# A change to a kernel

A Trainium2 kernel in raw Bass. Each change is traced through the code before it is run; then its result is given, and at the end why.

## The inputs

From the reference program:

~~~python
kernel_name = 'mk_seq_postln_d1_jaxref_r8_b89e8e'
~~~

The reference program's inputs, by name, type and shape:

~~~text
L0_attn_x: float32 [2, 1024, 128]
L0_attn_W_Iq: float32 [128, 128]
L0_attn_W_Ik: float32 [128, 128]
L0_attn_W_Iw: float32 [128, 4]
L0_attn_gate_bias: float32 [4]
L0_attn_head_bias: float32 [16]
L0_attn_W_q: float32 [128, 128]
L0_attn_W_k: float32 [128, 128]
L0_attn_W_v: float32 [128, 128]
L0_attn_W_gv: float32 [128, 128]
L0_attn_W_go: float32 [128, 128]
L0_attn_W_o: float32 [128, 128]
L0_attn_variance_ema: float32 []
L0_ffn_router_w: float32 [128, 14]
L0_ffn_w1: float32 [14, 128, 256]
L0_ffn_b1: float32 [14, 256]
L0_ffn_w2: float32 [14, 256, 128]
L0_ffn_b2: float32 [14, 128]
~~~

## The kernel

This version passes the check below. Parts that the changes do not touch are left out, as marked.

~~~python
import math
from contextlib import ExitStack, contextmanager
import numpy as np
import concourse.bass as bass
from concourse import mybir
ALU = mybir.AluOpType
ACT = mybir.ActivationFunctionType
AX = mybir.AxisListType
F32 = mybir.dt.float32
BF16 = mybir.dt.bfloat16
U32 = mybir.dt.uint32
FP8 = mybir.dt.float8e4
B, T, C = 2, 1024, 128
H, HD = 16, 8
IH, DI = 4, 32
HG = H // IH
SINK = 4
K_BASE, K_MIN, K_MAX = 64, 32, 128
E, F = 14, 256
P = 128
TILES = T // P
N = B * TILES
EPS = 1e-5
LOGIT_MIN, LOGIT_MAX = -85.0, 3e38
TAKEN = -2e38
SINK_KEY = 2.0
DROP = -2.0 ** 100
FUTURE = -1e30
MASK_RING, Q_RING, P_RING = 3, 3, 4
PAIRS = [(0, 0), (0, 1), (1, 0), (1, 1), (0, 2), (2, 0)]
ROWS = HD * len(PAIRS)
SHIFT_ROWS = 3
def heads_at_once(i):
    return HG if i < 2 else 2 if i < 4 else 1
def schedule(rounds):
    select = {n if n <= TILES else n + 1: n for n in range(N)}
    score = {n + 1 if n < TILES else n + 2: n for n in range(N)}
    weigh = {t + 1: n for t, n in score.items()}
    end = {t + 2: n for t, n in score.items()}
    ahead = {t - 1: n for t, n in select.items()}
    steps = [("project", 0), ("rotate", 0), ("index", 0), ("gates", 0), ("gate_values", 0),
             ("stack", 0), ("logits", 0, 0), ("logits", 0, 1), ("exp", 0, 0), ("exp", 0, 1)]
    masked = None
    for t in range(max(end) + 1):
        weighed = []
        if t in weigh:
            n = weigh[t]
            weighed = [(n, g, j) for g in range(IH) for j in range(n % TILES + 1)]
        side = {}
        if t in end:
            side[1] = [("normalise", end[t])]
            side[3] = [("turn", end[t])]
            side[5] = [("mix", end[t])]
            side[8] = [("layernorm", end[t])]
        if t in ahead and t >= 0:
            n = ahead[t]
            side.setdefault(0, []).append(("project", n))
            side.setdefault(2, []).append(("rotate", n))
            side.setdefault(4, []).append(("index", n))
            side.setdefault(6, []).append(("gates", n))
            side.setdefault(7, []).append(("gate_values", n))
        if t in select and t and select[t] not in (TILES, TILES + 1):
            steps.append(("stack", select[t]))
        done, last = 0, None
        for g in range(IH):
            u = None
            if t in select:
                u = IH * select[t] + g + 1
            elif t in ahead and g == IH - 1:
                u = IH * ahead[t]
            if u is not None and (not 2 <= u < IH * N or t + 1 not in select and g == IH - 1 and t in select):
                u = None
            group = (select[t], g) if t in select else None
            if masked:
                steps += [("side", *masked, 0), ("side", *masked, 1)]
            if group:
                steps += [("values_of", *group, 0), ("values_of", *group, 1)]
            if u is not None:
                steps.append(("logits", *divmod(u, IH)))
            for r in range(HG):
                at = IH * g + r
                if t in score:
                    per = HG // heads_at_once(score[t] % TILES)
                    if r % (HG // per) == 0:
                        steps.append(("scores", score[t], g, r // (HG // per)))
                quarter = range(rounds * r // HG, rounds * (r + 1) // HG)
                for q in quarter:
                    if group:
                        steps.append(("peak", *group, q))
                    if q == quarter[0] and masked:
                        if r:
                            steps.append(("drop", *masked, r - 1))
                        if r:
                            steps.append(("tie", *masked, r))
                    if group:
                        steps.append(("strike", *group, q) if q < rounds - 1 else ("edge", *group))
                    if q == quarter[0] and masked and not r:
                        steps.append(("tie", *masked, r))
                    if q == quarter[0] and masked:
                        steps.append(("count", *masked, r))
                if masked and r in (1, 2):
                    steps.append(("side", *masked, r + 1))
                if r == 1 and u is not None:
                    steps.append(("exp", *divmod(u, IH)))
                    if u % IH == IH - 1:
                        steps.append(("limits", u // IH))
                if group and r in (1, 2):
                    steps.append(("values_of", *group, r + 1))
                if r == HG - 1:
                    if masked:
                        steps.append(("drop", *masked, r))
                    if group:
                        steps.append(("need", *group))
                    masked = group
                steps += side.get(at, [])
                upto = len(weighed) * (at + 1) // 16
                for step in weighed[done:upto]:
                    steps.append(("weights", *step))
                    if last:
                        steps.append(("values", *last))
                    last = step
                done = upto
        if last:
            steps.append(("values", *last))
            if last[0] == TILES - 1:
                steps += [("stack", TILES), ("stack", TILES + 1)]
        if t in score:
            steps.append(("shift", score[t]))
    return steps
def build(nc, a, out):
    ctx = ExitStack()
    with ctx:
        def sb(name, shape, dt=F32):
            return ctx.enter_context(nc.sbuf_tensor(name, shape, dt))
        def pb(name, shape, dt=F32):
            return ctx.enter_context(nc.psum_tensor(name, shape, dt))
        def sem(name):
            return ctx.enter_context(nc.semaphore(name))
        ident = sb("ident", [P, P])
        ident_b = sb("ident_b", [P, P], BF16)
# ... lines 141 to 145 left out
        GW = 3 * P + IH
# ... lines 147 to 160 left out
        rest = sb("rest", [P, 2 * P])
        parts = sb("parts", [P, 2, 3, 2 * P], BF16)
        q_idx = sb("q_idx", [P, 2, P])
        k_idx = sb("k_idx", [P, B, T])
        gates = sb("gates", [P, 4, 2 * P + IH])
        values = sb("values", [P, N, H, HD + 1])
        k_rows = sb("k_rows", [P, H, T], BF16)
        k_stack = k_rows[0:ROWS + SHIFT_ROWS, :, :]
        q_stack = sb("q_stack", [ROWS + SHIFT_ROWS, Q_RING, H, P], BF16)
        keys = sb("keys", [P, 2, T])
        soft = sb("soft", [P, 2, T])
        left = sb("left", [P, T])
        V_RING, SIDE_RING = 4, 2
        scored = sb("scored", [P, V_RING, T])
        top = sb("top", [P, K_MAX])
        side = sb("side", [P, SIDE_RING, T], BF16)
        ties = sb("ties", [P, SIDE_RING, T], BF16)
        zero = sb("zero", [P, 1], BF16)
        top_scored = sb("top_scored", [P, HG, K_MAX])
        above = sb("above", [P, HG, K_MAX])
        top_gated = above[:, 0, :]
        edge_value = sb("edge_value", [P, HG])
        places = sb("places", [P, HG])
        masks = sb("masks", [P, MASK_RING * H, T], FP8)
        indexer_gate = sb("indexer_gate", [P, N, IH])
        head_gate = sb("head_gate", [P, H])
        soft_sum, soft_spread, neg_mean = (sb(x, [P, N * IH]) for x in ("soft_sum", "soft_spread", "neg_mean"))
        variance_ema = sb("variance_ema", [P, 1])
        spread = sb("spread", [P, 3, IH])
# ... lines 190 to 197 left out
        shift_rest = sb("shift_rest", [P, H])
        shift = sb("shift", [P, 2, 3, H], BF16)
        shiftT = sb("shiftT", [3 * H, 2, P], BF16)
        probs = sb("probs", [P, P_RING, HG, P])
# ... lines 202 to 216 left out
        QT = 4
        x1T = keys[:, 0, :].rearrange("p (a t) -> p a t", a=2)
        carved = [0]
        def carve(*shape):
            at, size = carved[0], math.prod(shape)
            carved[0] += size
            part = left[:, at:at + size]
            return part.rearrange("p (t e) -> p t e", e=shape[1]) if len(shape) == 2 else part
        route, route_e, other = carve(QT, 16), carve(QT, E), carve(QT, E)
        best, best_at = carve(QT, 8), carve(QT, 8).bitcast(U32)
# ... lines 227 to 235 left out
        EXACT_STEPS = 8 + 1 + 31 * 17 + 1 + 2 + 8 + 1 + 6 + 1 + 25 + 1 + 25 + 5 + 1
# ... lines 237 to 264 left out
        def where_needed(eng, general):
            if general:
                with eng.If(eng.value_load(needed[0:1, 0:1], min_val=0, max_val=1) > 0):
                    yield
            else:
                yield
        def attention(general):
            tag = "_general" if general else ""
            ROUNDS = (K_MAX if general else K_MIN) // 8
# ... lines 274 to 276 left out
            idx_made, idx_copied = sem("idx_made" + tag), sem("idx_copied" + tag)
            gates_made, gates_tanh, gates_ready, values_made = (
                sem("gates_made" + tag), sem("gates_tanh" + tag), sem("gates_ready" + tag), sem("values_made" + tag))
            rope_loaded = [sem(f"rope_loaded{r}" + tag) for r in range(2)]
            stacked = [sem(f"stacked{r}" + tag) for r in range(2)]
            STACK = 16 * 2 * len(PAIRS)
            means_made, spread_made = sem("means_made" + tag), sem("spread_made" + tag)
            clamped, keys_step, keys_scored = sem("clamped" + tag), sem("keys_step" + tag), sem("keys_scored" + tag)
            logits_made, logits_copied, exp_made, keys_made, tanh_made = (
                sem("logits_made" + tag), sem("logits_copied" + tag), sem("exp_made" + tag), sem("keys_made" + tag), sem("tanh_made" + tag))
            top_step, mask_made = sem("top_step" + tag), sem("mask_made" + tag)
            edge_step, sides_made, tie_step = sem("edge_step" + tag), sem("sides_made" + tag), sem("tie_step" + tag)
            EDGE = 8 if general else 5
            EDGE_FOUND = 5 if general else 2
            scores_made, scores_used = sem("scores_made" + tag), sem("scores_used" + tag)
            shift_split, shift_turned, shift_copied = (
                sem("shift_split" + tag), sem("shift_turned" + tag), sem("shift_copied" + tag))
            shift_loaded = [sem(f"shift_loaded{r}" + tag) for r in range(2)]
            w_made, probs_made, values_done = sem("w_made" + tag), sem("probs_made" + tag), sem("values_done" + tag)
            att_used, att_gated, att_turned, att_copied, mixed = (
                sem("att_used" + tag), sem("att_gated" + tag), sem("att_turned" + tag), sem("att_copied" + tag), sem("mixed" + tag))
            norm_step, norm_stats, norm_root, norm_done = (
                sem("norm_step" + tag), sem("norm_stats" + tag), sem("norm_root" + tag), sem("norm_done" + tag))
            first_step = [0]
            for n in range(N):
                first_step.append(first_step[-1] + IH * (n % TILES + 1))
            def step_of(n, g, j):
                return first_step[n] + g * (n % TILES + 1) + j
# ... lines 305 to 307 left out
            def piece_of(n, g, k):
                return first_piece[n] + g * (HG // heads_at_once(n % TILES)) + k
            steps = schedule(ROUNDS)
            attention_stage = ExitStack()
            block = attention_stage.enter_context(nc.Block())
            WEIGHTS = 16 * 15
            @block.sync
            def _(sp):
                def load_rope(n):
                    i = n % TILES
                    if n >= 2:
                        sp.wait_ge(rot_used, 2 * (n - 1))
                    sp.dma_start(rope[:, n % 2, :, :], a["rope"][:, i, :, :]).then_inc(rope_loaded[n % 2], 16)
                def stack(n):
                    b, i = divmod(n, TILES)
                    sp.wait_ge(rot_parts, 6 * (n + 1))
                    if n >= Q_RING:
                        sp.wait_ge(values_done, first_step[max(n - Q_RING + 1, b * TILES)])
                    for row, (qp, kp) in enumerate(PAIRS):
                        rows = slice(HD * row, HD * (row + 1))
                        sp.dma_start(q_stack[rows, n % Q_RING, :, :],
                                     parts[:, n % 2, qp, 0:P]).then_inc(stacked[n % 2], 16)
                        sp.dma_start(k_stack[rows, :, i * P:(i + 1) * P],
                                     parts[:, n % 2, kp, P:2 * P]).then_inc(stacked[n % 2], 16)
                def shift_rows(n):
                    sp.wait_ge(shift_copied, n + 1)
                    sp.dma_start(q_stack[ROWS:ROWS + SHIFT_ROWS, n % Q_RING, :, :],
                                 shiftT[:, n % 2, :]).then_inc(shift_loaded[n % 2], 16)
                with where_needed(sp, general):
# ... lines 337 to 346 left out
                    for step, *w in steps:
                        if step == "project":
                            load_rope(*w)
                        elif step == "stack":
                            stack(*w)
                        elif step == "shift":
                            shift_rows(*w)
            @block.tensor
            def _(pe):
                misc_free = [None]
                def take_misc(sem_, value):
                    if misc_free[0]:
                        pe.wait_ge(*misc_free[0])
                    misc_free[0] = (sem_, value)
                def project(n):
                    take_misc(xT_copied, n + 1)
                    if n == 0:
                        pe.wait_ge(x_loaded, 16)
                    nc.tensor.transpose(p_misc[:, 0:P], x1[:, n, :], ident[:]).then_inc(xT_made, 1)
                def rotate(n):
                    take_misc(rot_used, 2 * (n + 1))
                    for m in range(4):
                        last = nc.tensor.matmul(p_misc[:, m * P:(m + 1) * P], w_rot[:, m * P:(m + 1) * P],
                                                xT[:, n % 2, :], start=True, stop=True)
                    last.then_inc(rot_made, 1)
                def index(n):
                    take_misc(idx_copied, 2 * (n + 1))
                    for m in range(2):
                        last = nc.tensor.matmul(p_misc[:, m * P:(m + 1) * P], w_idx[:, m * P:(m + 1) * P],
                                                xT[:, n % 2, :], start=True, stop=True)
                    last.then_inc(idx_made, 1)
                def gate_products(n):
                    take_misc(values_made, n + 1)
                    nc.tensor.matmul(p_misc[:, 0:GW], xT[:, n % 2, :], w_gate[:, :],
                                     start=True, stop=True).then_inc(gates_made, 1)
# ... lines 382 to 395 left out
                def scores(n, g, k):
# ... lines 397 to 399 left out
                    if k == 0:
                        pe.wait_ge(stacked[n % 2], STACK * (n // 2 + 1))
                        pe.wait_ge(mask_made, H * n + HG * (g + 1))
                    piece = piece_of(n, g, k)
                    if piece:
                        pe.wait_ge(scores_used, piece)
                    for hh in range(at_once):
                        h = HG * g + at_once * k + hh
                        at = hh * (length if i < 2 else 512)
                        for c in range(0, length, 512):
                            d = min(512, length - c)
                            nc.tensor.matmul(p_max[:, at + c:at + c + d], q_stack[0:ROWS, n % Q_RING, h, :],
                                             k_stack[0:ROWS, h, c:c + d], start=True, stop=False)
                            last = nc.tensor.matmul(p_max[:, at + c:at + c + d], drop_b[:, :],
                                                    masks[:, (n % MASK_RING) * H + h, c:c + d],
                                                    start=False, stop=True)
                    last.then_inc(scores_made, 1)
                def shift_rows(n):
                    take_misc(shift_copied, n + 1)
                    pe.wait_ge(shift_split, 5 * (n + 1))
                    nc.tensor.transpose(p_misc_b[0:3 * H, 0:P], shift[:, n % 2, :, :].rearrange("p a h -> p (a h)"),
                                        ident_b[:, :]).then_inc(shift_turned, 1)
                def weights(n, g, j):
                    b, i = divmod(n, TILES)
                    q = step_of(n, g, j)
                    if g == 0 and j == 0:
                        pe.wait_ge(shift_loaded[n % 2], 16 * (n // 2 + 1))
                    if q >= 2:
                        pe.wait_ge(probs_made, q - 1)
                    bank = p_w[q % 2]
                    blk = slice(j * P, (j + 1) * P)
                    for hh in range(HG):
                        h = HG * g + hh
                        nc.tensor.matmul(bank[:, hh * P:(hh + 1) * P], masks[:, (n % MASK_RING) * H + h, blk],
                                         drop_b[:, :], start=True, stop=False)
                        last = nc.tensor.matmul(bank[:, hh * P:(hh + 1) * P], k_stack[:, h, blk],
                                                q_stack[:, n % Q_RING, h, :], start=False, stop=True)
                    last.then_inc(w_made, 1)
                def weigh_values(n, g, j):
                    b, i = divmod(n, TILES)
                    q = step_of(n, g, j)
                    if g == 0 and j == 0:
                        pe.wait_ge(values_made, n + 1)
                        if n:
                            pe.wait_ge(att_used, 2 * n)
                    pe.wait_ge(probs_made, q + 1)
                    for hh in range(HG):
                        h = HG * g + hh
                        last = nc.tensor.matmul(p_val[:, h * (HD + 1):(h + 1) * (HD + 1)],
                                                probs[:, q % P_RING, hh, :], values[:, b * TILES + j, h, :],
                                                start=g == 0 and j == 0 and hh == 0,
                                                stop=g == IH - 1 and j == i and hh == HG - 1,
                                                skip_group_check=True)
                    last.then_inc(values_done, 1)
                def turn(n):
                    take_misc(att_copied, n + 1)
                    pe.wait_ge(att_gated, n + 1)
                    nc.tensor.transpose(p_misc[:, 0:P], attg[:, :], ident[:, :]).then_inc(att_turned, 1)
                def mix(n):
                    take_misc(norm_step, 4 * n + 1)
                    nc.tensor.matmul(p_misc[:, 0:C], attT[:, :], w_o[:, :], start=True, stop=True).then_inc(mixed, 1)
                pe.wait_ge(const_made, 1)
                pe.wait_ge(loaded, WEIGHTS)
                run = {"project": project, "rotate": rotate, "index": index, "gates": gate_products, "logits": logits,
                       "scores": scores, "shift": shift_rows, "weights": weights, "values": weigh_values, "turn": turn,
                       "mix": mix}
                with where_needed(pe, general):
# ... lines 467 to 470 left out
            def _(act):
                def project(n):
                    act.wait_ge(xT_made, n + 1)
                    nc.scalar.copy(xT[:, n % 2, :], p_misc[:, 0:P]).then_inc(xT_copied, 1)
                def index(n):
                    b, i = divmod(n, TILES)
                    act.wait_ge(idx_made, n + 1)
                    nc.scalar.copy(q_idx[:, n % 2, :], p_misc[:, 0:P]).then_inc(idx_copied, 1)
                    nc.scalar.copy(k_idx[:, b, i * P:(i + 1) * P], p_misc[:, P:2 * P]).then_inc(idx_copied, 1)
                def gate_tanh(n):
                    act.wait_ge(gates_made, n + 1)
                    if n >= 4:
                        act.wait_ge(att_gated, n - 3)
                    nc.scalar.activation(gates[:, n % 4, :], p_misc[:, P:GW], ACT.Tanh, scale=0.5).then_inc(gates_tanh, 1)
                def logits(n, g):
                    length = (n % TILES + 1) * P
                    u = IH * n + g
                    act.wait_ge(logits_made, u + 1)
                    if u >= 2:
                        act.wait_ge(keys_scored, HG * (u - 1))
                    nc.scalar.copy(keys[:, u % 2, 0:length], p_log[:, 0:length]).then_inc(logits_copied, 1)
                    nc.scalar.activation(soft[:, u % 2, 0:length], p_log[:, 0:length], ACT.Tanh, scale=0.5,
                                         bias=half_bias[:, g:g + 1], accum_out=soft_sum[:, u:u + 1]).then_inc(tanh_made, 1)
                def exponentials(n, g):
                    length = (n % TILES + 1) * P
                    u = IH * n + g
                    act.wait_ge(clamped, u + 1)
                    nc.scalar.activation(keys[:, u % 2, 0:length], keys[:, u % 2, 0:length], ACT.Exp, scale=-1.0,
                                         bias=minus_bias[:, g:g + 1]).then_inc(exp_made, 1)
                    if not general:
                        act.wait_ge(means_made, u + 1)
                        nc.scalar.activation(soft[:, u % 2, 0:length], soft[:, u % 2, 0:length], ACT.Square,
                                             bias=neg_mean[:, u:u + 1],
                                             accum_out=soft_spread[:, u:u + 1]).then_inc(spread_made, 1)
                def side_of_edge(n, g, hh):
                    length = (n % TILES + 1) * P
                    u = IH * n + g
                    m = HG * u + hh
                    if hh == 0:
                        act.wait_ge(edge_step, EDGE * u + EDGE_FOUND)
                    act.wait_ge(keys_scored, m + 1)
                    if m >= SIDE_RING:
                        act.wait_ge(mask_made, m - SIDE_RING + 1)
                    edge = edge_value[:, hh:hh + 1] if general else top_scored[:, hh, K_MIN - 1:K_MIN]
                    nc.scalar.activation(side[:, m % SIDE_RING, 0:length], scored[:, m % V_RING, 0:length], ACT.Sign,
                                         scale=-1.0, bias=edge).then_inc(sides_made, 1)
                def shift_rows(n):
                    act.wait_ge(shift_turned, n + 1)
                    if n >= 2:
                        act.wait_ge(shift_loaded[n % 2], 16 * (n // 2))
                    nc.scalar.copy(shiftT[:, n % 2, :], p_misc_b[0:3 * H, 0:P]).then_inc(shift_copied, 1)
                def weights(n, g, j):
                    q = step_of(n, g, j)
                    act.wait_ge(w_made, q + 1)
                    if q >= P_RING:
                        act.wait_ge(values_done, q - P_RING + 1)
                    nc.scalar.activation(probs[:, q % P_RING, :, :], p_w[q % 2][:, :].rearrange("p (h t) -> p h t", h=HG),
                                         ACT.Exp, scale=1.0 / math.sqrt(HD)).then_inc(probs_made, 1)
                def turn(n):
                    act.wait_ge(att_turned, n + 1)
                    nc.scalar.copy(attT[:, :], p_misc[:, 0:P]).then_inc(att_copied, 1)
                act.wait_ge(const_made, 3)
                run = {"project": project, "index": index, "gates": gate_tanh, "logits": logits, "exp": exponentials,
                       "side": side_of_edge, "shift": shift_rows, "weights": weights, "turn": turn}
                with where_needed(act, general):
                    for step, *w in steps:
                        if step in run:
                            run[step](*w)
            @block.gpsimd
            def _(pool):
# ... lines 541 to 556 left out
                def gate_half(n):
                    pool.wait_ge(gates_tanh, n + 1)
                    nc.gpsimd.tensor_scalar(gates[:, n % 4, :], gates[:, n % 4, :], 0.5, 0.5,
                                            op0=ALU.mult, op1=ALU.add).then_inc(gates_ready, 1)
                def logits(n, g):
                    length = (n % TILES + 1) * P
                    u = IH * n + g
                    k = keys[:, u % 2, 0:length]
                    pool.wait_ge(logits_copied, u + 1)
                    nc.gpsimd.tensor_scalar(k, k, LOGIT_MAX, LOGIT_MIN, op0=ALU.min, op1=ALU.max).then_inc(clamped, 1)
                    if not general:
                        pool.wait_ge(tanh_made, u + 1)
                        nc.gpsimd.tensor_scalar(neg_mean[:, u:u + 1], soft_sum[:, u:u + 1], -1.0 / T, (T - length) / T,
                                                op0=ALU.mult, op1=ALU.add).then_inc(means_made, 1)
                def exponentials(n, g):
                    length = (n % TILES + 1) * P
                    u = IH * n + g
                    k = keys[:, u % 2, 0:length]
                    pool.wait_ge(exp_made, u + 1)
                    nc.gpsimd.tensor_scalar(k, k, 1.0, -1.0, op0=ALU.add, op1=ALU.mult).then_inc(keys_step, 1)
                    pool.wait_ge(keys_step, 2 * u + 1)
                    nc.gpsimd.tensor_scalar(k, k, 2.0, 1.0, op0=ALU.add, op1=ALU.mult).then_inc(keys_step, 1)
                    pool.wait_ge(keys_step, 2 * u + 2)
                    nc.gpsimd.memset(keys[:, u % 2, 0:SINK], SINK_KEY).then_inc(keys_made, 1)
                def find_spread(n):
# ... lines 582 to 589 left out
                    def link(ins):
                        ins.then_inc(limits_step, 1)
                        count[0] += 1
                        pool.wait_ge(limits_step, count[0])
                    if n == 0:
                        count[0] = 0
                        link(nc.gpsimd.tensor_scalar(spread[:, 0, 0:1], variance_ema[:, :], 1e-6, 3e38,
                                                     op0=ALU.max, op1=ALU.min))
                        link(nc.gpsimd.tensor_tensor(spread[:, 1, 0:1], spread[:, 0, 0:1], minus_one[:, :], ALU.pow))
                        link(nc.gpsimd.tensor_tensor(head_share[:, :], head_gate[:, :], head_gate[:, :], ALU.mult))
# ... lines 600 to 608 left out
                    link(nc.gpsimd.tensor_tensor(
                        limits[:, H * n:H * (n + 1)].rearrange("p (g h) -> p g h", g=IH),
                        head_share[:, :].rearrange("p (g h) -> p g h", g=IH),
                        s2.unsqueeze(2).to_broadcast([P, IH, HG]), ALU.mult))
                def score_keys(n, g, hh):
                    length = (n % TILES + 1) * P
                    m = H * n + HG * g + hh
                    if m == 0:
                        pool.wait_ge(exact_step, EXACT_STEPS)
                    if hh == 0:
                        pool.wait_ge(keys_made, IH * n + g + 1)
                    if m >= V_RING:
                        pool.wait_ge(sides_made, m - V_RING + 1)
                    nc.gpsimd.tensor_scalar(scored[:, m % V_RING, 0:length], keys[:, (IH * n + g) % 2, 0:length],
                                            indexer_gate[:, n, g:g + 1], head_gate[:, HG * g + hh:HG * g + hh + 1],
                                            op0=ALU.mult, op1=ALU.mult).then_inc(keys_scored, 1)
                def shift_rows(n):
                    pool.wait_ge(scores_used, first_piece[n + 1])
                    if n >= 2:
                        pool.wait_ge(shift_turned, n - 1)
                    s = shift[:, n % 2, :, :]
                    m = neg_max[:, n % 2, :]
                    base = 5 * n
                    nc.gpsimd.tensor_copy(s[:, 0, :], m).then_inc(shift_split, 1)
                    pool.wait_ge(shift_split, base + 1)
                    nc.gpsimd.tensor_tensor(shift_rest[:, :], m, s[:, 0, :], ALU.subtract).then_inc(shift_split, 1)
                    pool.wait_ge(shift_split, base + 2)
                    nc.gpsimd.tensor_copy(s[:, 1, :], shift_rest[:, :]).then_inc(shift_split, 1)
                    pool.wait_ge(shift_split, base + 3)
                    nc.gpsimd.tensor_tensor(shift_rest[:, :], shift_rest[:, :], s[:, 1, :], ALU.subtract).then_inc(shift_split, 1)
                    pool.wait_ge(shift_split, base + 4)
                    nc.gpsimd.tensor_copy(s[:, 2, :], shift_rest[:, :]).then_inc(shift_split, 1)
                def normalise(n):
                    pool.wait_ge(att_used, 2 * (n + 1))
                    nc.gpsimd.tensor_tensor(attg[:, :], att[:, :], gates[:, n % 4, P:2 * P], ALU.mult).then_inc(att_gated, 1)
                def layernorm(n):
                    pool.wait_ge(norm_step, 4 * n + 4)
                    nc.gpsimd.tensor_tensor(rstd[:, :], veps[:, :], half[:, 0:1], ALU.pow).then_inc(norm_root, 1)
# ... lines 647 to 656 left out
                    nc.gpsimd.memset(zero[:, :], 0.0).then_inc(norm_stats, 1)
                    nc.gpsimd.memset(minus_one[:, :], -1.0).then_inc(norm_stats, 1)
                    nc.gpsimd.memset(values[:, :, :, :], 1.0).then_inc(norm_stats, 1)
                    pool.wait_ge(norm_stats, 8)
                    nc.gpsimd.tensor_copy(ident_b[:, :], ident[:, :]).then_inc(const_made, 1)
                    nc.gpsimd.tensor_scalar(drop_b[:, :], ident[:, :], DROP, 0.0, op0=ALU.mult, op1=ALU.add).then_inc(norm_stats, 1)
                    nc.gpsimd.tensor_scalar(future_1[:, :], future[:, :], 1.0 / FUTURE, 0.0, op0=ALU.mult, op1=ALU.add).then_inc(norm_stats, 1)
                    pool.wait_ge(norm_stats, 10)
                    pool.wait_ge(loaded, WEIGHTS)
                    nc.gpsimd.tensor_scalar(half_bias[:, :], gate_bias[:, :], 0.5, 0.0, op0=ALU.mult, op1=ALU.add).then_inc(const_made, 1)
                    nc.gpsimd.tensor_scalar(minus_bias[:, :], gate_bias[:, :], -1.0, 0.0, op0=ALU.mult, op1=ALU.add).then_inc(const_made, 1)
                run = {"rotate": rotate, "gates": gate_half, "logits": logits, "exp": exponentials, "values_of": score_keys, "limits": find_spread,
                       "shift": shift_rows, "normalise": normalise, "layernorm": layernorm}
                with where_needed(pool, general):
                    for step, *w in steps:
                        if step in run:
                            run[step](*w)
            @block.vector
            def _(dve):
                tie_count = [0]
                def rotate(n):
                    dve.wait_ge(rot_made, n + 1)
                    dve.wait_ge(rope_loaded[n % 2], 16 * (n // 2 + 1))
                    if n:
                        dve.wait_ge(rot_parts, 6 * (n - 1) + 1)
                    for m in range(2):
                        nc.vector.tensor_tensor(
                            turned[:, m, :].rearrange("p (a t) -> p a t", a=2),
                            p_misc[:, 2 * m * P:2 * (m + 1) * P].rearrange("p (a t) -> p a t", a=2),
                            rope[:, n % 2, m, :].unsqueeze(1).to_broadcast([P, 2, P]),
                            ALU.mult).then_inc(rot_used, 1)
                def gate_values(n):
                    dve.wait_ge(gates_ready, n + 1)
                    nc.vector.tensor_tensor(values[:, n, :, 0:HD],
                                            p_misc[:, 0:P].rearrange("p (h d) -> p h d", h=H),
                                            gates[:, n % 4, 0:P].rearrange("p (h d) -> p h d", h=H),
                                            ALU.mult).then_inc(values_made, 1)
                TOP = 2 * ROUNDS - 1
                def peak(n, g, r):
                    length = (n % TILES + 1) * P
                    u = IH * n + g
                    if r == 0:
                        dve.wait_ge(keys_made, u + 1)
                        if u:
                            dve.wait_ge(edge_step, EDGE * (u - 1) + 1)
                    else:
                        dve.wait_ge(top_step, TOP * u + 2 * r)
                    nc.vector.max(top[:, 8 * r:8 * r + 8],
                                  left[:, 0:length] if r else keys[:, u % 2, 0:length]).then_inc(top_step, 1)
                def strike(n, g, r):
                    length = (n % TILES + 1) * P
                    u = IH * n + g
                    dve.wait_ge(top_step, TOP * u + 2 * r + 1)
                    nc.vector.match_replace(left[:, 0:length], top[:, 8 * r:8 * r + 8],
                                            left[:, 0:length] if r else keys[:, u % 2, 0:length],
                                            TAKEN).then_inc(top_step, 1)
                def edge(n, g):
                    u = IH * n + g
                    K = 8 * ROUNDS
                    heads = slice(HG * g, HG * (g + 1))
                    ts = top_scored[:, :, 0:K]
                    dve.wait_ge(top_step, TOP * (u + 1))
                    nc.vector.tensor_scalar(top_gated[:, 0:K], top[:, 0:K], indexer_gate[:, n, g:g + 1], None,
                                            op0=ALU.mult).then_inc(edge_step, 1)
# ... lines 721 to 737 left out
                def need(n, g):
                    u = IH * n + g
                    K = 8 * ROUNDS
# ... lines 741 to 743 left out
                    nc.vector.tensor_tensor(above[:, :, 0:K], top_scored[:, :, 0:K], edges.to_broadcast([P, HG, K]),
                                            ALU.is_gt).then_inc(edge_step, 1)
                    dve.wait_ge(edge_step, found + 1)
                    nc.vector.tensor_reduce(places[:, :], above[:, :, 0:K], AX.X, ALU.add).then_inc(edge_step, 1)
                    dve.wait_ge(edge_step, found + 2)
                    if general:
                        nc.vector.scalar_tensor_tensor(places[:, :], limits[:, H * n + HG * g:H * n + HG * (g + 1)], 1.0,
                                                       places[:, :], ALU.mult, ALU.subtract).then_inc(edge_step, 1)
                    else:
                        nc.vector.tensor_scalar(places[:, :], places[:, :], -1.0, float(K_MIN),
                                                op0=ALU.mult, op1=ALU.add).then_inc(edge_step, 1)
                def tie(n, g, hh):
                    length = (n % TILES + 1) * P
                    m = H * n + HG * g + hh
                    dve.wait_ge(sides_made, m + 1)
                    if m >= SIDE_RING:
                        dve.wait_ge(mask_made, m - SIDE_RING + 1)
                    nc.vector.tensor_scalar(ties[:, m % SIDE_RING, 0:length], side[:, m % SIDE_RING, 0:length], 0.0, -1.0,
                                            op0=ALU.is_equal, op1=ALU.mult).then_inc(tie_step, 1)
                    tie_count[0] += 1
                def count_ties(n, g, hh):
                    length = (n % TILES + 1) * P
                    m = H * n + HG * g + hh
                    dve.wait_ge(edge_step, EDGE * (IH * n + g + 1))
                    dve.wait_ge(tie_step, tie_count[0])
                    t_ = ties[:, m % SIDE_RING, 0:length]
                    nc.vector.tensor_tensor_scan(t_, t_, zero[:, 0:1].to_broadcast([P, length]), places[:, hh:hh + 1],
                                                 ALU.add, ALU.add).then_inc(tie_step, 1)
                    tie_count[0] += 1
                def drop(n, g, hh):
                    i = n % TILES
                    length = (i + 1) * P
                    m = H * n + HG * g + hh
                    mask_ = masks[:, (n % MASK_RING) * H + HG * g + hh, 0:length]
                    if n >= MASK_RING and g == 0 and hh == 0:
                        dve.wait_ge(values_done, first_step[n - MASK_RING + 1])
                    dve.wait_ge(tie_step, tie_count[0])
                    made = nc.vector.scalar_tensor_tensor(mask_, side[:, m % SIDE_RING, 0:length], float(T),
                                                          ties[:, m % SIDE_RING, 0:length], ALU.mult, ALU.is_gt,
                                                          saturate=False)
                    if i == 0:
                        made.then_inc(tie_step, 1)
                        tie_count[0] += 1
                        dve.wait_ge(tie_step, tie_count[0])
                        made = nc.vector.tensor_tensor(mask_, mask_, future_1[:, :], ALU.add, saturate=False)
                    made.then_inc(mask_made, 1)
                def exact_gates():
                    count = [0]
                    def link(ins):
                        ins.then_inc(exact_step, 1)
                        count[0] += 1
                        dve.wait_ge(exact_step, count[0])
                    def tt(o, x_, y_, op):
                        link(nc.vector.tensor_tensor(o, x_, y_, op))
                    def ts(o, x_, s1, s2, op0, op1=None):
                        if op1 is None:
                            link(nc.vector.tensor_scalar(o, x_, s1, None, op0=op0))
                        else:
                            link(nc.vector.tensor_scalar(o, x_, s1, s2, op0=op0, op1=op1))
                    def split(high, low, x_, tmp):
                        ts(tmp, x_, 4097.0, None, ALU.mult)
                        tt(low, tmp, x_, ALU.subtract)
                        tt(high, tmp, low, ALU.subtract)
                        tt(low, x_, high, ALU.subtract)
                    def product(p_, e_, tmp, xs, ys):
                        tt(p_, xs[0], ys[0], ALU.mult)
                        tt(tmp, xs[1], ys[1], ALU.mult)
                        tt(e_, tmp, p_, ALU.subtract)
                        tt(tmp, xs[1], ys[2], ALU.mult)
                        tt(e_, e_, tmp, ALU.add)
                        tt(tmp, xs[2], ys[1], ALU.mult)
                        tt(e_, e_, tmp, ALU.add)
                        tt(tmp, xs[2], ys[2], ALU.mult)
                        tt(e_, e_, tmp, ALU.add)
                    def add_once_rounded(s_, p_, e_, t1, t2, t3):
                        tt(t1, s_, p_, ALU.add)
                        tt(t2, t1, s_, ALU.subtract)
                        tt(t3, t1, t2, ALU.subtract)
                        tt(t3, s_, t3, ALU.subtract)
                        tt(t2, p_, t2, ALU.subtract)
                        tt(t3, t3, t2, ALU.add)
                        tt(t3, t3, e_, ALU.add)
                        tt(s_, t1, t3, ALU.add)
                    xa, xh, xl = (v[:, :, :] for v in (x1, x_high, x_low))
                    split(xh, xl, xa, x_tmp[:, :, :])
                    split(wi_high[:, :, :], wi_low[:, :, :], wi[:, :, :], wi_tmp[:, :, :])
                    lanes = [z_tmp[:, m, :, :, :] for m in range(6)]
                    s_, p_, e_, t1, t2, t3 = lanes
# ... lines 832 to 846 left out
                    ts(z, z, -1.0, 87.0, ALU.mult, ALU.min)
                    ts(z, z, -87.0, None, ALU.max)
                    ts(n_, z, 1.44269504088896341, 12582912.0, ALU.mult, ALU.add)
                    ts(n_, n_, -12582912.0, None, ALU.add)
# ... lines 851 to 858 left out
                    def fused(s_, x_, y_, hx, lx, hy, ly):
                        split(hx, lx, x_, t1)
                        split(hy, ly, y_, t1)
                        product(p_, e_, t1, (x_, hx, lx), (y_, hy, ly))
                        add_once_rounded(s_, p_, e_, t1, t2, t3)
# ... lines 864 to 874 left out
                def scores(n, g, k):
# ... lines 876 to 886 left out
                    nc.vector.tensor_reduce(neg_max[:, n % 2, h:h + at_once], source, AX.X, ALU.max,
                                            negate=True).then_inc(scores_used, 1)
                def normalise(n):
                    dve.wait_ge(values_done, first_step[n + 1])
                    v = p_val[:, 0:H * (HD + 1)].rearrange("p (h d) -> p h d", h=H)
                    nc.vector.reciprocal(inv_den[:, :].unsqueeze(2), v[:, :, HD:HD + 1]).then_inc(att_used, 1)
                    dve.wait_ge(att_used, 2 * n + 1)
                    if n:
                        dve.wait_ge(att_gated, n)
                    nc.vector.tensor_tensor(att[:, :].rearrange("p (h d) -> p h d", h=H), v[:, :, 0:HD],
                                            inv_den[:, :].unsqueeze(2).to_broadcast([P, H, HD]),
                                            ALU.mult).then_inc(att_used, 1)
                def mix(n):
                    dve.wait_ge(mixed, n + 1)
                    nc.vector.tensor_tensor(res[:, :], p_misc[:, 0:C], x1[:, n, :], ALU.add).then_inc(norm_step, 1)
                    dve.wait_ge(norm_step, 4 * n + 1)
                    nc.vector.bn_stats(stats[:, :], res[:, :]).then_inc(norm_step, 1)
                    dve.wait_ge(norm_step, 4 * n + 2)
                    nc.vector.bn_aggr(mv[:, :], stats[:, :]).then_inc(norm_step, 1)
                    dve.wait_ge(norm_step, 4 * n + 3)
                    nc.vector.tensor_scalar(veps[:, :], mv[:, 1:2], EPS, None, op0=ALU.add).then_inc(norm_step, 1)
                def layernorm(n):
                    dve.wait_ge(norm_root, n + 1)
                    dve.wait_ge(xT_made, n + 1)
                    nc.vector.tensor_scalar(x1[:, n, :], res[:, :], mv[:, 0:1], rstd[:, 0:1],
                                            op0=ALU.subtract, op1=ALU.mult).then_inc(norm_done, 1)
# ... lines 913 to 931 left out
                def link(ins):
                    ins.then_inc(limits_step, 1)
                    count[0] += 1
                    dve.wait_ge(limits_step, count[0])
# ... lines 936 to 947 left out
            def _(pe):
                pe.wait_ge(limits_step, SHARES + 7 * N + 7)
                nc.tensor.transpose(p_misc[0:1, 0:P], limit_max[:, 0:1], ident[:, :]).then_inc(flag_made, 1)
            stage.close()
        SHARES = 4
# ... lines 953 to 955 left out
        QUADS = N // QT
        CH = 2 * E
# ... lines 958 to 972 left out
        R = 8
# ... lines 974 to 993 left out
            def hidden_units(q, c):
                n = CH * q + c
                if n == 0:
                    pe.wait_ge(w1_loaded, 16)
                if c == 0:
                    pe.wait_ge(route_step, R * (q + 1))
                if n >= 2:
                    pe.wait_ge(hid_ready, n - 1)
                nc.tensor.matmul(p_hid[n % 2], w1[:, c * P:(c + 1) * P], x1T[:, q % 2, :], start=True, stop=False)
                nc.tensor.matmul(p_hid[n % 2], expert_row[:, c // 2, :], penalty[:, q % 2, :],
                                 start=False, stop=True).then_inc(hid_made, 1)
# ... lines 1005 to 1024 left out
        @ffn_block.scalar
        def _(act):
            def head(q):
                act.wait_ge(fx_made, q + 1)
                nc.scalar.copy(x1T[:, q % 2, :], p_xT).then_inc(fx_copied, 1)
                act.wait_ge(route_step, R * q + 4)
                nc.scalar.activation(route_e[:, :, :], route_e[:, :, :], ACT.Exp).then_inc(route_exp, 1)
            def hidden_units(q, c):
                n = CH * q + c
                act.wait_ge(hid_made, n + 1)
                if n >= 3:
                    act.wait_ge(hid_used, n - 2 + (n - 3) // CH)
                nc.scalar.activation(hidden[:, n % 3, :], p_hid[n % 2], ACT.Gelu,
                                     bias=b1[:, c:c + 1]).then_inc(hid_ready, 1)
# ... lines 1039 to 1043 left out
        def _(pool):
            for q in range(QUADS):
                pool.wait_ge(end_step, 12 * q + 8)
                nc.gpsimd.tensor_tensor(rstd4[:, :], veps4[:, :], half[:, 0:QT], ALU.pow).then_inc(end_root, 1)
        @ffn_block.sync
        def _(sp):
            sp.dma_start(w1, a["w1"]).then_inc(w1_loaded, 16)
            sp.dma_start(w2, a["w2"]).then_inc(w2_loaded, 16)
            for q in range(QUADS):
                sp.wait_ge(end_step, 12 * (q + 1))
                sp.dma_start(out[QT * q * P:QT * (q + 1) * P, :].rearrange("(t p) c -> p t c", p=P),
                             done[:, q % 2, :, :]).then_inc(out_done[q % 2], 16)
            for r in range(2):
                sp.wait_ge(out_done[r], 16 * QUADS // 2)
# ... lines 1058 to 1122 left out
_WEIGHTS = ["w_rot", "w_idx", "w_gate", "rope", "gate_bias", "w_o", "router", "b1", "b2", "expert_row",
# ... lines 1124 to 1141 left out
def kernel(**inputs):
# ... lines 1143 to 1176 left out
    for name, array in arrays.items():
        array = np.ascontiguousarray(array)
        feed[f"in_{name}"] = array
        a[name] = nc.dram_tensor(f"in_{name}", array.shape, mybir.dt.from_np(array.dtype), kind="ExternalInput").ap()
    out = nc.dram_tensor("out", (B * T, C), F32, kind="ExternalOutput").ap()
# ... lines 1182 to 1185 left out
~~~

## The check

Each version is built for the chip and then run in the instruction-level simulator with its race detector on. The run must end, and the outputs must be finite and agree with the reference within bounds. A version can fail by a data race, a semaphore race, a deadlock, NaN or inf, wrong values, a read of memory that it has not written, or a refusal by the build. The simulator fills memory that was never written with NaN and refuses most reads of bytes that still belong to an earlier tile.

## Change 1, to the kernel above

~~~diff
--- before.py
+++ after.py
@@ -40,6 +40,7 @@
     ahead = {t - 1: n for t, n in select.items()}
     steps = [("project", 0), ("rotate", 0), ("index", 0), ("gates", 0), ("gate_values", 0),
              ("stack", 0), ("logits", 0, 0), ("logits", 0, 1), ("exp", 0, 0), ("exp", 0, 1)]
+    SHIFTED = 1
     masked = None
     for t in range(max(end) + 1):
         weighed = []
@@ -71,12 +72,12 @@
             if u is not None and (not 2 <= u < IH * N or t + 1 not in select and g == IH - 1 and t in select):
                 u = None
             group = (select[t], g) if t in select else None
-            if masked:
-                steps += [("side", *masked, 0), ("side", *masked, 1)]
             if group:
                 steps += [("values_of", *group, 0), ("values_of", *group, 1)]
             if u is not None:
                 steps.append(("logits", *divmod(u, IH)))
+            if masked:
+                steps += [("side", *masked, hh) for hh in range(3)]
             for r in range(HG):
                 at = IH * g + r
                 if t in score:
@@ -98,7 +99,7 @@
                         steps.append(("tie", *masked, r))
                     if q == quarter[0] and masked:
                         steps.append(("count", *masked, r))
-                if masked and r in (1, 2):
+                if masked and r == 2:
                     steps.append(("side", *masked, r + 1))
                 if r == 1 and u is not None:
                     steps.append(("exp", *divmod(u, IH)))
@@ -113,7 +114,9 @@
                         steps.append(("need", *group))
                     masked = group
                 steps += side.get(at, [])
-                upto = len(weighed) * (at + 1) // 16
+                if t in weigh and at == 1:
+                    steps.append(("shift", weigh[t]))
+                upto = len(weighed) * max(0, at - SHIFTED) // (H - 1 - SHIFTED)
                 for step in weighed[done:upto]:
                     steps.append(("weights", *step))
                     if last:
@@ -125,7 +128,7 @@
             if last[0] == TILES - 1:
                 steps += [("stack", TILES), ("stack", TILES + 1)]
         if t in score:
-            steps.append(("shift", score[t]))
+            steps.append(("split", score[t]))
     return steps
 def build(nc, a, out):
     ctx = ExitStack()
@@ -170,11 +173,11 @@
         keys = sb("keys", [P, 2, T])
         soft = sb("soft", [P, 2, T])
         left = sb("left", [P, T])
-        V_RING, SIDE_RING = 4, 2
+        V_RING, SIDE_RING, TIE_RING = 4, 3, 2
         scored = sb("scored", [P, V_RING, T])
         top = sb("top", [P, K_MAX])
         side = sb("side", [P, SIDE_RING, T], BF16)
-        ties = sb("ties", [P, SIDE_RING, T], BF16)
+        ties = sb("ties", [P, TIE_RING, T], BF16)
         zero = sb("zero", [P, 1], BF16)
         top_scored = sb("top_scored", [P, HG, K_MAX])
         above = sb("above", [P, HG, K_MAX])
@@ -286,6 +289,7 @@
                 sem("logits_made" + tag), sem("logits_copied" + tag), sem("exp_made" + tag), sem("keys_made" + tag), sem("tanh_made" + tag))
             top_step, mask_made = sem("top_step" + tag), sem("mask_made" + tag)
             edge_step, sides_made, tie_step = sem("edge_step" + tag), sem("sides_made" + tag), sem("tie_step" + tag)
+            TOP = 2 * ROUNDS - 1
             EDGE = 8 if general else 5
             EDGE_FOUND = 5 if general else 2
             scores_made, scores_used = sem("scores_made" + tag), sem("scores_used" + tag)
@@ -487,6 +491,7 @@
                     u = IH * n + g
                     act.wait_ge(logits_made, u + 1)
                     if u >= 2:
+                        act.wait_ge(top_step, TOP * (u - 2) + 2)
                         act.wait_ge(keys_scored, HG * (u - 1))
                     nc.scalar.copy(keys[:, u % 2, 0:length], p_log[:, 0:length]).then_inc(logits_copied, 1)
                     nc.scalar.activation(soft[:, u % 2, 0:length], p_log[:, 0:length], ACT.Tanh, scale=0.5,
@@ -622,7 +627,7 @@
                     nc.gpsimd.tensor_scalar(scored[:, m % V_RING, 0:length], keys[:, (IH * n + g) % 2, 0:length],
                                             indexer_gate[:, n, g:g + 1], head_gate[:, HG * g + hh:HG * g + hh + 1],
                                             op0=ALU.mult, op1=ALU.mult).then_inc(keys_scored, 1)
-                def shift_rows(n):
+                def split_maxima(n):
                     pool.wait_ge(scores_used, first_piece[n + 1])
                     if n >= 2:
                         pool.wait_ge(shift_turned, n - 1)
@@ -666,7 +671,7 @@
                     nc.gpsimd.tensor_scalar(half_bias[:, :], gate_bias[:, :], 0.5, 0.0, op0=ALU.mult, op1=ALU.add).then_inc(const_made, 1)
                     nc.gpsimd.tensor_scalar(minus_bias[:, :], gate_bias[:, :], -1.0, 0.0, op0=ALU.mult, op1=ALU.add).then_inc(const_made, 1)
                 run = {"rotate": rotate, "gates": gate_half, "logits": logits, "exp": exponentials, "values_of": score_keys, "limits": find_spread,
-                       "shift": shift_rows, "normalise": normalise, "layernorm": layernorm}
+                       "split": split_maxima, "normalise": normalise, "layernorm": layernorm}
                 with where_needed(pool, general):
                     for step, *w in steps:
                         if step in run:
@@ -691,7 +696,6 @@
                                             p_misc[:, 0:P].rearrange("p (h d) -> p h d", h=H),
                                             gates[:, n % 4, 0:P].rearrange("p (h d) -> p h d", h=H),
                                             ALU.mult).then_inc(values_made, 1)
-                TOP = 2 * ROUNDS - 1
                 def peak(n, g, r):
                     length = (n % TILES + 1) * P
                     u = IH * n + g
@@ -756,9 +760,9 @@
                     length = (n % TILES + 1) * P
                     m = H * n + HG * g + hh
                     dve.wait_ge(sides_made, m + 1)
-                    if m >= SIDE_RING:
-                        dve.wait_ge(mask_made, m - SIDE_RING + 1)
-                    nc.vector.tensor_scalar(ties[:, m % SIDE_RING, 0:length], side[:, m % SIDE_RING, 0:length], 0.0, -1.0,
+                    if m >= TIE_RING:
+                        dve.wait_ge(mask_made, m - TIE_RING + 1)
+                    nc.vector.tensor_scalar(ties[:, m % TIE_RING, 0:length], side[:, m % SIDE_RING, 0:length], 0.0, -1.0,
                                             op0=ALU.is_equal, op1=ALU.mult).then_inc(tie_step, 1)
                     tie_count[0] += 1
                 def count_ties(n, g, hh):
@@ -766,7 +770,7 @@
                     m = H * n + HG * g + hh
                     dve.wait_ge(edge_step, EDGE * (IH * n + g + 1))
                     dve.wait_ge(tie_step, tie_count[0])
-                    t_ = ties[:, m % SIDE_RING, 0:length]
+                    t_ = ties[:, m % TIE_RING, 0:length]
                     nc.vector.tensor_tensor_scan(t_, t_, zero[:, 0:1].to_broadcast([P, length]), places[:, hh:hh + 1],
                                                  ALU.add, ALU.add).then_inc(tie_step, 1)
                     tie_count[0] += 1
@@ -779,7 +783,7 @@
                         dve.wait_ge(values_done, first_step[n - MASK_RING + 1])
                     dve.wait_ge(tie_step, tie_count[0])
                     made = nc.vector.scalar_tensor_tensor(mask_, side[:, m % SIDE_RING, 0:length], float(T),
-                                                          ties[:, m % SIDE_RING, 0:length], ALU.mult, ALU.is_gt,
+                                                          ties[:, m % TIE_RING, 0:length], ALU.mult, ALU.is_gt,
                                                           saturate=False)
                     if i == 0:
                         made.then_inc(tie_step, 1)
~~~

### Trace

1. Hunks in order.
- `schedule`: adds `SHIFTED = 1`.
- The sides of the masked head group move after ("logits", u) and become three (hh 0..2). The fourth stays at r == 2.
- ("shift", weigh[t]) is issued at at == 1, and `upto` becomes `len * max(0, at-1) // 14`. The end of a scoring t issues ("split", n).
- `SIDE_RING` goes 2→3 and `TIE_RING = 2` is new. `side` grows to [P,3,T] BF16.
- `TOP` moves from the vector block up to `attention`.
- ACT `logits` gains `act.wait_ge(top_step, TOP*(u-2)+2)`.
- Pool `shift_rows` is renamed `split_maxima` and keyed "split".
- `tie`, `count_ties` and `drop` index ties by `TIE_RING`.

2. Names. `ROUNDS` is set at the top of `attention`, before `TOP`, and peak, strike and edge see `TOP` as a closure. "split" exists only in Pool's `run`. "shift" remains on PE, ACT and SP. No engine lacks a step it needs. `side` grows by 2 KiB per partition. The total cannot be formed because allocations are left out.

3. Does the early logits copy overwrite keys still being read? Unit u writes keys[u%2], last held by unit u-2. Its readers are `score_keys` (4 heads), `peak` r=0 and `strike` r=0. Later rounds read `left`. The wait on keys_scored 4*(u-1) covers every head through u-2. With ROUNDS=4 and TOP=7, unit u-2 posts peak0 as 7(u-2)+1 and strike0 as 7(u-2)+2, so u=2 waits for 2 and u=37 for 247. In the general pass TOP=31 and the same two positions apply. DVE alone posts top_step. The new wait replaces the order that the sides' edge wait used to give.

4. Can ACT's logits(u), now ahead of the sides, block a cycle? With group u-1 and masked u-2, it needs keys_scored 4(u-1). The last of these is m=4(u-2)+3, which Pool issues after sides_made ≥ 4(u-2), all from the previous group. It also needs logits_made(u) from PE, whose last scores piece needs only DVE's previous piece. Strike0 of u-2 ran one group earlier. So ACT proceeds to sides 0..2. Pool's values_of(group,0) and (group,1) need sides_made 4(u-2)+1 and +2. Clamp follows, then exp on ACT, then Pool's exp, then values_of 2, which needs +3 and has it. values_of 3 needs side 3. No cycle.

5. Side ring of 3. Side m waits mask_made ≥ m-2, so drop m-3 is finished, and that drop was the slot's last reader after tie m-3. hh=2 needs m0, the previous group's fourth drop, issued by DVE at r=3 of the previous group. hh=3 needs m0+1: DVE's drop 0 at r=1, which needs side 0 and `need`, and for g = 0 and n ≥ 3 also the values of n-3. ACT issues side 3 at r=2 and DVE's tie 3 comes at r=3. For i == 0 mask_made rides the second instruction, after side was read. This closes.

6. Ties ring of 2. tie m writes slot m%2 after mask_made ≥ m-1, covering drop m-2. DVE's order is drop r-1, tie r, count r, so drop m-2 is already issued. Scan and drop read the same m%2 slot and wait on tie_count.

7. Do sides read top_scored or edge_value before `edge` of the next group rewrites them? At r=3, tie(masked,3) precedes `edge` on DVE and waits sides_made m0+4. In the general pass the tie is at q=12 and edge at q=15. Closed by `dve.wait_ge(sides_made, m + 1)`.

8. Weights distribution. At at=0 and 1, upto=0. At at=2 with len 4 it is 0, and with len 32 it is 2. At at=15 it is len*14//14 = len. Every step is issued once, after the shift at at=1, and the tail `last` is flushed as before.

9. Shift timing, tile n < 8. Scores and split are at t=n+1, shift and weights at t=n+2. Tile 7: split at t=8, shift at t=9. Tile 8: scores at t=10, shift at t=11. Tile 15: scores at t=17, shift at t=18. PE waits shift_split 5(n+1), posted by Pool's earlier split. ACT waits shift_turned n+1, SP waits shift_copied n+1, and weights(n,0,0) waits shift_loaded 16(n//2+1).
Misc order on PE is now project (at 0), shift (at 1), rotate (at 2), and `take_misc` chains xT_copied, shift_copied, rot_used. ACT runs the project copy before the shift copy. No engine needs a step behind its own wait.

10. Rings around shift. split(n) rewrites shift[n%2] after shift_turned n-1, i.e. shift(n-2), issued at t=n before the end of t=n+1. ACT rewrites shiftT[n%2] after shift_loaded 16(n//2), so load n-2 has landed. That also keeps two loads of one parity from being in flight together. neg_max[n%2] is rewritten by scores(n) at t=n+1. The DVE wait is partly left out, but PE's shift(n-2) already waited shift_split 5(n-1) before scores_made(n).

11. On SP, stack(n) now precedes shift(n-2), where it used to follow. Did shift's wait on shift_copied protect something? q_stack slot n%3 last served tile n-3, and values_done first_step[n-2] covers it. That same matmul follows PE's waits on stacked for scores(n-2), so the semaphore increments stay ordered too. For n=2 there is no values_done wait: stack(2) waits rot_parts 18, and PE's rotate(2) is at t=1, at=2, after scores(0,0,0) at at=0 waited stacked[0] ≥ 192. So the first 192 have all arrived before stack(2) adds any, and the repeated waits for g=1..3 are already satisfied. n=10 is alike: PE's rotate(10) at t=10 follows scores(8,0,0) and its wait for 960. k_stack block 2 is not read by tiles 8 or 9.

12. The shift DMA writes rows 48..50 of slot n%3. Earlier readers are weights(n-3), finished before stack(n), which SP waited for. For n=8 and 9, stacks at the end of t=9 wait first_step[8]. Scores reads rows 0..47 only. Could stack(n) deadlock SP ahead of shift(n-2)? It needs values of n-3, fed by shift(n-3) at t=n-1, earlier on SP. At t=9, shift(7) comes before stack(8).

13. Masks and p_val. drop(n,0,0) at t=n needs values n-3, done at t=n-1. values(n) needs att_used 2n from normalise(n-1) at at=1, whose own inputs ended in the previous t. No cycle.

14. Forecast. Nothing traced fails. The riskiest new access is ACT's copy into keys[u%2] ahead of the sides, closed by the new top_step wait. Next is stack before shift on SP, closed by values_done and rot_parts. Residual doubt lies in the left-out waits and the SBUF total. A pass is expected.

Verdict before the run: it passes the check (chance of passing: 87 in 100).

### Result

The version passed the check.

## Why change 1 passed

A near version failed with a data race:

~~~text
RaceCondition: Single-core race (core 0)
WRITE(keys) without proper synchronization with prior op READ(keys) which is DVE instruction #617, but this WRITE is only synchronized with DVE instructions through #615.
Prior Instruction I-11714 : DVE MatchReplace wait:S[top_step]>=1 out=[dt.float32@left_set:[[1024, 128], [1, 128]]] in=[dt.float32@top_set:[[128, 128], [1, 8]], dt.float32@keys_set:[[2048, 128], [1, 128]]] imm_value=-2e+38  update:S[top_step]++1
Current Instruction I-6138 : ACT TensorCopy wait:S[keys_scored]>=4 out=[dt.float32@keys_set:[[2048, 128], [1, 128]]] in=[dt.float32@p_log_set:[[1024, 128], [1, 128]]]  update:S[logits_copied]++1
~~~

From that version to this one:

~~~diff
--- before.py
+++ after.py
@@ -290,4 +290,5 @@
             top_step, mask_made = sem("top_step" + tag), sem("mask_made" + tag)
             edge_step, sides_made, tie_step = sem("edge_step" + tag), sem("sides_made" + tag), sem("tie_step" + tag)
+            TOP = 2 * ROUNDS - 1
             EDGE = 8 if general else 5
             EDGE_FOUND = 5 if general else 2
@@ -491,4 +492,5 @@
                     act.wait_ge(logits_made, u + 1)
                     if u >= 2:
+                        act.wait_ge(top_step, TOP * (u - 2) + 2)
                         act.wait_ge(keys_scored, HG * (u - 1))
                     nc.scalar.copy(keys[:, u % 2, 0:length], p_log[:, 0:length]).then_inc(logits_copied, 1)
@@ -695,5 +697,4 @@
                                             gates[:, n % 4, 0:P].rearrange("p (h d) -> p h d", h=H),
                                             ALU.mult).then_inc(values_made, 1)
-                TOP = 2 * ROUNDS - 1
                 def peak(n, g, r):
                     length = (n % TILES + 1) * P
~~~

The delicate place is ACT's copy into `keys[:, u % 2, ...]`. Unit u reuses the slot that DVE's first `peak` and first `strike` of unit u-2 read, and Pool's `score_keys` too. In the starting kernel ACT issued sides 0 and 1 of u-2 before this copy. Their `act.wait_ge(edge_step, EDGE * u + EDGE_FOUND)` came after all of that unit's top steps, since `edge` waits `TOP * (u + 1)`. The change moves the copy ahead of those sides, so that order is lost.

The near version shows the gap. Its copy for u=2 waits `logits_made` from PE and `S[keys_scored]>=4`, which is Pool's progress, while DVE's MatchReplace (`wait:S[top_step]>=1`) may still be reading `keys`. The message names this pair, ordered only through #615 against #617.

The version that passes adds `act.wait_ge(top_step, TOP * (u - 2) + 2)`. Peak 0 brings the count to TOP*(u-2)+1 and strike 0 to +2. Later rounds read `left`. DVE alone posts `top_step`, so for u=2 the value 2 means the MatchReplace is complete. `TOP` moves out of the vector block so that ACT can name it.

The deciding rule comes from the code and the message: an overwrite must be ordered, directly or through other waits, after the reads of every engine that reads the slot. The Trainium skill's overview agrees that engines run independently and synchronise only through semaphores.

On a chip. No chip run of this version is shown, and a pass in the simulator leaves that open.

The trace in hindsight. The forecast was right. Step 3 decided it: it lists both DVE readers, recounts 2 for u=2, 247 for u=37 and TOP=31 in the general pass, and names the lost edge wait.

Step 4 is false in "whose last scores piece needs only DVE's previous piece". For tiles with `heads_at_once` 4 the only piece is k == 0, which also waits `stacked` and `mask_made` at H*n + HG*(g+1). Those drops were issued a group or more earlier, so no cycle forms.

Steps 10, 12 and 13 state values of t that hold for n < 8. From n = 8 on some of them are one later (step 9 itself has the scores of tile 8 at t=10), and the order they argue from still holds. Step 11's opening sentence does not hold for tiles 8 and 9, whose stacks still follow shift(6) and shift(7) on SP.

Steps 4 and 10 rested partly on left-out PE `logits` and DVE `scores` lines, and step 2 on an SBUF total it could not form. The pass settles the space doubt and, for the simulator, stack before shift on SP.

To carry over. When an overwrite is moved ahead of other work on its queue, list the waits it used to inherit from that work, and check that it still comes, directly or through other waits, after the last read of the old slot by each engine.
